# A change to a kernel

A Trainium2 kernel in raw Bass. Each change is traced through the code before it is run; then its result is given, and at the end why.

## The inputs

From the reference program:

~~~python
kernel_name = 'mk_gnn_preln_d1_gnn_r32_8086b9'
_drawn_inputs = setup_inputs
def setup_inputs(seed: int=0):
    np.random.seed(seed)
    _w = jnp.asarray
    def _rec_inputs():
        import jax
        import jax.numpy as jnp
        _gk = jax.random.key(seed)
        x = -0.000202 + 1 * jax.random.normal(jax.random.fold_in(_gk, 1), (50000, 128), jnp.float32)
        src = jax.random.randint(jax.random.fold_in(_gk, 2), (50000,), 0, 50000, jnp.int32)
        dst = jax.random.randint(jax.random.fold_in(_gk, 3), (50000,), 0, 50000, jnp.int32)
        _o = jnp.argsort(dst, stable=True)
        src = src[_o]
        dst = dst[_o]
        edge_attr_64 = 0.000155561 + 1.00019 * jax.random.normal(jax.random.fold_in(_gk, 11), (50000, 64), jnp.float32)
        return (x, src, dst, edge_attr_64)
    x, src, dst, edge_attr_64 = _rec_inputs()
    def _L0_gnn_setup():
        import jax, jax.numpy as jnp
        import numpy as np
        N_NODES, N_EDGES = (50000, 18750)
        NODE_DIM, EDGE_DIM = (128, 64)
        H, HD = (4, 32)
        key = jax.random.key(seed)
        k = jax.random.split(key, 6)
        node_features = jax.random.normal(k[0], (N_NODES, NODE_DIM), jnp.float32)
        edge_indices = jax.random.randint(k[1], (2, N_EDGES), 0, N_NODES, jnp.int32)
        edge_features = jax.random.normal(k[2], (N_EDGES, EDGE_DIM), jnp.float32)
        W_node = jax.random.normal(k[3], (H * HD, NODE_DIM), jnp.float32) / np.sqrt(NODE_DIM).astype(np.float32)
        W_edge = jax.random.normal(k[4], (H * HD, EDGE_DIM), jnp.float32) / np.sqrt(EDGE_DIM).astype(np.float32)
        a = jax.random.normal(k[5], (H, 3 * HD), jnp.float32)
        return {'node_features': node_features, 'edge_indices': edge_indices, 'edge_features': edge_features, 'W_node': W_node, 'W_edge': W_edge, 'a': a}
    _L0_gnn_all = _L0_gnn_setup()
    _L0_gnn_in = {k: v for k, v in _L0_gnn_all.items() if k in ('W_node', 'W_edge', 'a')}
    del _L0_gnn_all
    return {'x': x, 'src': src, 'dst': dst, 'edge_attr_64': edge_attr_64, 'L0_gnn_W_node': _L0_gnn_in['W_node'], 'L0_gnn_W_edge': _L0_gnn_in['W_edge'], 'L0_gnn_a': _L0_gnn_in['a']}
def setup_inputs(seed=0):
    import zlib
    import numpy as np
    out = dict(_drawn_inputs(seed))
    spreads = {}
    factors = {}
    for name, (base, spread) in spreads.items():
        noise = np.random.default_rng([zlib.crc32(name.encode()), seed]).standard_normal(out[name].shape)
        drawn = base * np.exp(spread * noise) if base else spread * noise
        out[name] = jnp.asarray(drawn.astype(out[name].dtype))
    for name, factor in factors.items():
        out[name] = (out[name] * factor).astype(out[name].dtype)
    return out
~~~

## The kernel

This version passes the check below. Parts that the changes do not touch are left out, as marked.

~~~python
import itertools
import numpy as np
import concourse.bass as bass
from concourse import mybir
from contextlib import ExitStack
LOOP = 15
class Step:
    def __init__(self, turn, at):
        self.turn, self.at = turn, at
    def __add__(self, n):
        return Step(self.turn, self.at + n)
    def value(self, scale=1, plus=0):
        const = scale * self.at + plus
        return const if self.turn is None else self.turn * (LOOP * scale) + const
    def turns(self, ring, scale=1, plus=0):
        const = scale * (self.at // ring) + plus
        return const if self.turn is None else self.turn * (LOOP // ring * scale) + const
def general_path(nc, x, src, dst, edge, out, flag, w_h, w_tgt, w_edge, ident, ones, ring, banks):
    f32, i32 = mybir.dt.float32, mybir.dt.int32
    ALU, ACT, AX = mybir.AluOpType, mybir.ActivationFunctionType, mybir.AxisListType
    N, D = x.shape
    E, K = edge.shape
    H = w_tgt.shape[1]
    HD = D // H
    HC = D + H
    EPS = 1e-5
    NEWTON = 3
    GT = 125
    TILES = E // GT
    assert TILES * GT == E and N == E
    node_table = nc.dram_tensor("node_table_scratch", (N, HC + H), f32, kind="Internal").ap()
    max_table = nc.dram_tensor("max_table_scratch", (N, H), f32, kind="Internal").ap()
    sum_table = nc.dram_tensor("sum_table_scratch", (N, H + 1), f32, kind="Internal").ap()
    edge_scratch = nc.dram_tensor("edge_scratch", (E, K), f32, kind="Internal").ap()
    ctx = ExitStack()
    with ctx:
        used = 0
        def tile(width):
            nonlocal used
            used += width
            return ring[0:GT, used - width:used]
        def sem(name):
            return ctx.enter_context(nc.semaphore(name))
        rows, centred, squares, relu, relu_T = tile(D), tile(D), tile(D), tile(D), ring[0:D, 4 * D:4 * D + GT]
        used += D
        total, mean, square_sum, variance, rstd, root = (tile(1) for _ in range(6))
# ... lines 47 to 52 left out
        z_a, z_b, att, positive, tile_max, old_max, new_max = (tile(H) for _ in range(7))
# ... lines 54 to 72 left out
        def applies(engine):
            return engine.If(engine.value_load(flag[0:1, 0:1], min_val=0, max_val=1) < 1)
# ... lines 75 to 118 left out
            def gather(tile, table, ids, gathered):
                gp.indirect_dma_start(out=tile, out_offset=None, in_=table,
                                      in_offset=bass.IndirectOffsetOnAxis(ap=ids, axis=0)).then_inc(gathered, 16)
            def scatter(table, tile, ids, written):
                gp.indirect_dma_start(out=table, out_offset=bass.IndirectOffsetOnAxis(ap=ids, axis=0), in_=tile,
                                      in_offset=None).then_inc(written, 16)
# ... lines 125 to 154 left out
            def same_destination(t, steps, k):
                nc.vector.tensor_copy(dst_f, dst_id).then_inc(steps, 1)
                nc.vector.tensor_copy(dst_fs, dst_ids).then_inc(steps, 1)
                dve.wait_ge(steps, k(2))
                nc.vector.tensor_scalar(equal, dst_fs, dst_f, None, ALU.is_equal).then_inc(steps, 1)
# ... lines 160 to 264 left out
        def _(pe):
            with applies(pe):
# ... lines 267 to 272 left out
                with pe.Fori(0, TILES) as t:
# ... lines 274 to 277 left out
                    pe.wait_ge(spread_ready, t + 1)
                    nc.tensor.matmul(p_a[0:GT, 0:H * GT], ones[0:GT, 0:GT], spread, start=True, stop=True).then_inc(spread_done, 1)
                with pe.Fori(0, TILES) as t:
                    pe.wait_ge(b_exp, t + 1)
                    nc.tensor.matmul(p_a[0:GT, 0:H + 1], equal, ex, start=True, stop=True).then_inc(b_summed, 1)
                with pe.Fori(0, TILES) as t:
                    pe.wait_ge(c_message, t + 1)
                    nc.tensor.matmul(p_a[0:GT, 0:D], equal, message, start=True, stop=True).then_inc(c_summed, 1)
def gat_layer(nc, x, src, dst, edge, w_node, w_edge, att, out):
    f32, i32, bf16 = mybir.dt.float32, mybir.dt.int32, mybir.dt.bfloat16
    ALU, ACT, AX = mybir.AluOpType, mybir.ActivationFunctionType, mybir.AxisListType
    N, D = x.shape
    E, K = edge.shape
    H = att.shape[0]
    HD = D // H
    EPS = 1e-5
    NEWTON = 3
    P = 128
    NT = 100
    UNITS = N // NT
    GU = 4
    STEPS = UNITS // GU
    GB = 5
    BU = GU * GB
    BATCHES = STEPS // GB
    UH = BU * H
    LONG = 3 * GB
    BR = LONG // GB
    SHORT = 5
    TURNED, MULTIPLIED, WEIGHED, SUMMED = 1, 2, 2 * GB, 2 * GB + 1
    COPIED, STORED = SUMMED + 1, SUMMED + 2
    AHEAD = 3
    HC = D + H
    UC, UP = 4, UNITS // 4
    BL = 125
    NB = E // BL
    BP, BC = 100, NB // 100
    assert UNITS * NT == N and STEPS * GU == UNITS and BATCHES * GB == STEPS and NB * BL == E
    assert UC * UP == UNITS and BP * BC == NB and 2 * K == P and D == P and N == E
    start_scratch = nc.dram_tensor("window_start_scratch", (UNITS,), i32, kind="Internal").ap()
    flag_scratch = nc.dram_tensor("same_as_before_scratch", (UNITS, H, P + 1), f32, kind="Internal").ap()
    rel_scratch = nc.dram_tensor("relative_node_scratch", (UNITS * P,), bf16, kind="Internal").ap()
    ctx = ExitStack()
    with ctx:
        def sb(name, shape, dt=f32):
            return ctx.enter_context(nc.sbuf_tensor(name, shape, dt))
        def pb(name, shape, dt=f32):
            return ctx.enter_context(nc.psum_tensor(name, shape, dt))
        def sem(name):
            return ctx.enter_context(nc.semaphore(name))
        ident = sb("ident", [P, P])
# ... lines 329 to 331 left out
        node_number = sb("node_number", [NT, 1])
# ... lines 333 to 337 left out
        w_h = sb("w_h", [D, HC])
        w_tgt = sb("w_tgt", [D, H])
        w_edge2 = sb("w_edge2", [P, 2, H])
# ... lines 341 to 352 left out
        hs = sb("hs", [P, BR, BU, HC])
        o = sb("o", [NT, GB, GU, D])
        mask = sb("mask", [P, SHORT, GU, NT])
        rel_row = sb("rel_row", [NT, GB, GU, P], bf16)
        maskT = sb("maskT", [NT, BR, BU, P], bf16)
        moments = sb("moments", [P, BR, BU, 2, 2, 3])
        wcol = sb("wcol", [P, BR, BU, H])
        rstd = sb("rstd", [P, BR, BU, 2])
# ... lines 361 to 386 left out
        ef = sb("ef", [P, GB, GU, K])
        efT = sb("efT", [P, SHORT, 2, P])
# ... lines 389 to 391 left out
        rsT = sb("rsT", [D, SHORT, GU, P])
        rnT = sb("rnT", [D, SHORT, GU, NT])
# ... lines 394 to 396 left out
        tgt = sb("tgt", [NT, BU, H])
# ... lines 398 to 400 left out
        z_src = sb("z_src", [P, BU, H])
        z_tgt = sb("z_tgt", [P, BU, H])
        z_a = sb("z_a", [P, BU, H])
# ... lines 404 to 419 left out
        wrow = sb("wrow", [UH, P])
        p_src = pb("p_src", [P, GU, P])
        p_node = pb("p_node", [P, 512])
        p_z = pb("p_z", [P, 512])
        p_misc = pb("p_misc", [P, 512])
        p_h = pb("p_h", [P, 2, 512])
        p_out = pb("p_out", [P, GU, D])
        p_att = pb("p_att", [P, 512])
        pn = p_node[:, 0:GU * NT].rearrange("p (u n) -> p u n", u=GU)
        pe_T = p_misc[:, 0:2 * P].rearrange("p (q e) -> p q e", q=2)
        ph = p_h[:, :, 0:2 * HC].rearrange("p b (u c) -> p b u c", u=2)
        p_edge = p_att[:, 0:BR * UH].rearrange("p (b u h) -> p b u h", b=BR, u=BU)
        p_tgt = p_att[0:NT, BR * UH:(BR + 1) * UH].rearrange("p (u h) -> p u h", u=BU)
        p_z3 = p_z[:, 0:3 * UH].rearrange("p (u k h) -> p u k h", u=BU, k=3)
        pz_T = p_z[0:UH, 3 * UH:3 * UH + P]
        pw_c = p_z[:, 3 * UH + P:4 * UH + P].rearrange("p (u h) -> p u h", u=BU)
# ... lines 436 to 449 left out
        edge_loaded = [sem(f"edge_loaded{i}") for i in range(GB)]
# ... lines 451 to 454 left out
        src_T, node_T, edge_T, maskT_ready = sem("src_T"), sem("node_T"), sem("edge_T"), sem("maskT_ready")
        src_T_sb, node_T_sb, edge_T_sb = sem("src_T_sb"), sem("node_T_sb"), sem("edge_T_sb")
        h_done, h_sb, tgt_done, edge_done = sem("h_done"), sem("h_sb"), sem("tgt_done"), sem("edge_done")
# ... lines 458 to 460 left out
        tgt_steps, tgt3_ready, z3_done = sem("tgt_steps"), sem("tgt3_ready"), sem("z3_done")
        z_steps, z_ready, z_T, flag_steps = sem("z_steps"), sem("z_ready"), sem("z_T"), sem("flag_steps")
        max_steps, mseg_ready, diff_ready = sem("max_steps"), sem("mseg_ready"), sem("diff_ready")
        em_ready, ex_ready = sem("em_ready"), sem("ex_ready")
        sum_steps, wrow_ready, w_T, w_col = sem("sum_steps"), sem("wrow_ready"), sem("w_T"), sem("w_col")
        held_steps, held_ready, held_summed, holds_ready = (sem("held_steps"), sem("held_ready"), sem("held_summed"),
                                                            sem("holds_ready"))
        windows = ExitStack()
        windows_path = windows.enter_context(nc.Block())
        def pipeline(engine, step):
            head, last = STORED + LONG - 1, STEPS + STORED
            turns = (STEPS - 1 - head) // LOOP
            for t in range(head):
                step(Step(None, t), t)
            with engine.Fori(0, turns) as turn:
                for t in range(head, head + LOOP):
                    step(Step(turn, t), t)
            for t in range(head + turns * LOOP, last):
                step(Step(None, t), t)
        def within(s, at_least=0):
            return s.turn is not None or at_least <= s.at < STEPS
        def wait(engine, semaphore, value):
            if not isinstance(value, int) or value > 0:
                engine.wait_ge(semaphore, value)
        def place(s):
            return (s.at // GB) % BR, slice(s.at % GB * GU, s.at % GB * GU + GU)
        @windows_path.sync
# ... lines 488 to 529 left out
            def step(t, at):
                for s in ([t + n for n in range(AHEAD)] if t.turn is None and at == 0 else []) + [t + AHEAD]:
                    if within(s):
                        load_rows(s)
                        load_nodes(s)
                        load_edges(s)
                        if s.at % GB == 0:
                            load_flags(s)
                s = t + -STORED
                if within(s):
                    sp.wait_ge(out_ready, s.value(1, 1))
                    sp.dma_start(out[bass.ds(s.value(GU * NT), GU * NT), :].rearrange("(u n) d -> n u d", u=GU),
                                 o[:, s.at % GB, :, :]).then_inc(out_stored[s.at % GB], 16)
# ... lines 543 to 577 left out
            def step(t, at):
                if t.turn is None and at == 0:
                    for k in range(3):
                        gather(t + k)
                if within(t + 3):
                    gather(t + 3)
            pipeline(gp, step)
        @windows_path.vector
        def _(dve):
# ... lines 587 to 653 left out
            def statistics(s, chain):
                b, us = place(s)
                dve.wait_ge(src_gathered[s.at % GB], s.turns(GB, 16 * GU, 16 * GU))
                flat = moments[:, b, :, :, :, :].rearrange("p u a c m -> p u a (c m)")
                for i, u in enumerate(range(us.start, us.stop)):
                    nc.vector.bn_stats(flat[:, u, 0, :], xs[:, s.at % GB, i, :]).then_inc(stats_raw, 1)
                    next(chain, None)
                dve.wait_ge(node_loaded[s.at % LONG], s.turns(LONG, 16, 16))
                for u in range(us.start, us.stop):
                    nc.vector.bn_stats(flat[0:NT, u, 1, :], xn[:, b, u, :]).then_inc(stats_raw, 1)
                    next(chain, None)
            def means(s):
                b, us = place(s)
                half = moments[:, b, us, :, :, :]
                wait(dve, node_relu, s.value(1, 1 - SHORT))
                dve.wait_ge(stats_raw, s.value(2 * GU, 2 * GU))
                nc.vector.scalar_tensor_tensor(negmean2[:, s.at % SHORT, :, :], half[:, :, :, 0, 1], -1.0, half[:, :, :, 1, 1],
                                               ALU.mult, ALU.subtract).then_inc(means_ready, 1)
            def masks(s):
                b, us = place(s)
                wait(dve, sums_done, s.value(1, 1 - SHORT))
                nc.vector.tensor_tensor(mask[:, s.at % SHORT, :, :], node_iota[:, :].unsqueeze(1).broadcast_to([P, GU, NT]),
                                        rel_col[:, bass.ds(s.value(GU), GU)].unsqueeze(2).broadcast_to([P, GU, NT]),
                                        ALU.is_equal).then_inc(mask_ready, 1)
            def row_masks(s):
                b, us = place(s)
                dve.wait_ge(rel_loaded[s.at % GB], s.turns(GB, 16, 16))
                wait(dve, z3_done, s.turns(GB, 1, 1 - BR))
                nc.vector.tensor_scalar(maskT[:, b, us, :], rel_row[:, s.at % GB, :, :], node_number[:, 0:1], None,
                                        ALU.is_equal).then_inc(maskT_ready, 1)
            def weigh(s):
                b, us = place(s)
                dve.wait_ge(w_col, s.turns(GB, 1, 1))
                wait(dve, sums_done, s.value(1, 1 - SHORT))
                nc.vector.tensor_tensor(v[:, s.at % SHORT, :, :].rearrange("p u (h j) -> p u h j", h=H),
                                        hs[:, b, us, 0:D].rearrange("p u (h j) -> p u h j", h=H),
                                        wcol[:, b, us, :].unsqueeze(3).broadcast_to([P, GU, H, HD]),
                                        ALU.mult).then_inc(v_ready, 1)
            def batch_of(s):
                return (s.at // GB) % BR, s.turns(GB)
            def variances(s):
                b, _ = batch_of(s)
                half = moments[:, b, :, :, :, :]
                k = lambda n: s.turns(GB, 4 + 3 * NEWTON, n)
                dve.wait_ge(means_ready, s.turns(GB, GB, GB))
                nc.vector.tensor_tensor(r4[:, :, :], half[:, :, :, 0, 1], half[:, :, :, 1, 1], ALU.subtract).then_inc(rstd_steps, 1)
                nc.vector.tensor_tensor(var4[:, :, :], half[:, :, :, 0, 2], half[:, :, :, 1, 2], ALU.add).then_inc(rstd_steps, 1)
                yield
                dve.wait_ge(rstd_steps, k(2))
                nc.vector.tensor_tensor(r4[:, :, :], r4[:, :, :], r4[:, :, :], ALU.mult).then_inc(rstd_steps, 1)
                nc.vector.tensor_scalar(var4[:, :, :], var4[:, :, :], 4.0 / D, 4.0 * EPS, ALU.mult, ALU.add).then_inc(rstd_steps, 1)
                yield
                dve.wait_ge(rstd_steps, k(4))
                nc.vector.tensor_tensor(var4[:, :, :], var4[:, :, :], r4[:, :, :], ALU.add).then_inc(var4_ready, 1)
                yield
                dve.wait_ge(var4_ready, s.turns(GB, 1, 1))
                nc.vector.tensor_scalar(rstd[:, b, :, :].bitcast(i32), var4[:, :, :].bitcast(i32), -0.5, float(0x5F3759DF),
                                        ALU.mult, ALU.add).then_inc(guess_ready, 1)
            def inverse_deviations(s):
                b, _ = batch_of(s)
                r = rstd[:, b, :, :]
                k = lambda n: s.turns(GB, 4 + 3 * NEWTON, n)
                dve.wait_ge(guess_ready, s.turns(GB, 1, 1))
                for i in range(NEWTON):
                    nc.vector.tensor_tensor(r4[:, :, :], r, r, ALU.mult).then_inc(rstd_steps, 1)
                    yield
                    dve.wait_ge(rstd_steps, k(5 + 3 * i))
                    nc.vector.scalar_tensor_tensor(r4[:, :, :], r4[:, :, :], -0.5, var4[:, :, :], ALU.mult, ALU.mult).then_inc(rstd_steps, 1)
                    yield
                    dve.wait_ge(rstd_steps, k(6 + 3 * i))
                    nc.vector.scalar_tensor_tensor(r, r4[:, :, :], 1.5, r, ALU.add, ALU.mult).then_inc(rstd_steps, 1)
                    yield
                    dve.wait_ge(rstd_steps, k(7 + 3 * i))
            def targets(s):
                b, _ = batch_of(s)
                dve.wait_ge(tgt_done, s.turns(GB, GB, GB))
                wait(dve, z3_done, s.turns(GB))
                k = lambda n: s.turns(GB, 5, n)
                nc.vector.tensor_tensor(tgt[:, :, :], p_tgt, rstd[0:NT, b, :, 1].unsqueeze(2).broadcast_to([NT, BU, H]),
                                        ALU.mult).then_inc(tgt_steps, 1)
                dve.wait_ge(h_sb, s.turns(GB, GB, GB))
                nc.vector.tensor_tensor(z_src[:, :, :], hs[:, b, :, D:HC], rstd[:, b, :, 0].unsqueeze(2).broadcast_to([P, BU, H]),
                                        ALU.mult).then_inc(z_steps, 1)
                yield
                dve.wait_ge(tgt_steps, k(1))
                nc.vector.tensor_copy(tgt3[:, :, 0, :], tgt[:, :, :]).then_inc(tgt_steps, 1)
                dve.wait_ge(edge_done, s.turns(GB, GB, GB))
                dve.wait_ge(z_steps, s.turns(GB, 4, 1))
                nc.vector.tensor_tensor(z_a[:, :, :], z_src[:, :, :], p_edge[:, b, :, :], ALU.add).then_inc(z_steps, 1)
                yield
                dve.wait_ge(tgt_steps, k(2))
                nc.vector.tensor_tensor(tgt_rest[:, :, :], tgt[:, :, :], tgt3[:, :, 0, :], ALU.subtract).then_inc(tgt_steps, 1)
                yield
                dve.wait_ge(tgt_steps, k(3))
                nc.vector.tensor_copy(tgt3[:, :, 1, :], tgt_rest[:, :, :]).then_inc(tgt_steps, 1)
                yield
                dve.wait_ge(tgt_steps, k(4))
                nc.vector.tensor_tensor(tgt_rest2[:, :, :], tgt_rest[:, :, :], tgt3[:, :, 1, :], ALU.subtract).then_inc(tgt_steps, 1)
                yield
                dve.wait_ge(tgt_steps, k(5))
                nc.vector.tensor_copy(tgt3[:, :, 2, :], tgt_rest2[:, :, :]).then_inc(tgt3_ready, 1)
            def attention(s):
                b, _ = batch_of(s)
                k = lambda n: s.turns(GB, 4, n)
                dve.wait_ge(z3_done, s.turns(GB, 1, 1))
                nc.vector.tensor_reduce(z_tgt[:, :, :], p_z3.rearrange("p u k h -> p u h k"), axis=AX.X, op=ALU.add).then_inc(z_steps, 1)
                yield
                dve.wait_ge(z_steps, k(3))
                nc.vector.tensor_tensor(z_b[:, :, :], z_a[:, :, :], z_tgt[:, :, :], ALU.add).then_inc(z_steps, 1)
                yield
                dve.wait_ge(z_steps, k(4))
                wait(dve, z_T, s.turns(GB))
                nc.vector.scalar_tensor_tensor(z_l[:, :, :], z_b[:, :, :], 0.2, z_b[:, :, :], ALU.mult, ALU.max).then_inc(z_ready, 1)
            def segments(s):
                b, _ = batch_of(s)
                dve.wait_ge(flags_loaded[b], s.turns(LONG, 16, 16))
                nc.vector.tensor_scalar(isend[:, :], flags[:, b, 1:P + 1], -1.0, 1.0, ALU.mult, ALU.add).then_inc(flag_steps, 1)
                nc.vector.tensor_tensor_scan(cfwd[:, :], flags[:, b, 0:P], ones[0:UH, :], 0.0, ALU.mult, ALU.add).then_inc(flag_steps, 1)
            def maxima(s):
                b, _ = batch_of(s)
                k = lambda n: s.turns(GB, 2, n)
                dve.wait_ge(z_T, s.turns(GB, 1, 1))
                nc.vector.tensor_tensor_scan(mfwd[:, :], flags[:, b, 0:P], pz_T, 0.0, ALU.mult, ALU.max).then_inc(max_steps, 1)
                yield
                dve.wait_ge(max_steps, k(1))
                dve.wait_ge(flag_steps, k(1))
                nc.vector.tensor_tensor(mend[:, :], mfwd[:, :], isend[:, :], ALU.mult).then_inc(max_steps, 1)
                yield
                dve.wait_ge(max_steps, k(2))
                wait(dve, em_ready, s.turns(GB))
                nc.vector.tensor_tensor_scan(mseg[:, ::-1], flags[:, b, 1:P + 1][:, ::-1], mend[:, ::-1], 0.0,
                                             ALU.mult, ALU.max).then_inc(mseg_ready, 1)
                yield
                dve.wait_ge(mseg_ready, s.turns(GB, 1, 1))
                wait(dve, ex_ready, s.turns(GB))
                nc.vector.tensor_tensor(diff[:, :], pz_T, mseg[:, :], ALU.subtract).then_inc(diff_ready, 1)
            def normalise(s):
                b, _ = batch_of(s)
                k = lambda n: s.turns(GB, 6, n)
                dve.wait_ge(ex_ready, s.turns(GB, 1, 1))
                nc.vector.tensor_tensor_scan(sfwd[:, :], flags[:, b, 0:P], ex[:, :], 0.0, ALU.mult, ALU.add).then_inc(sum_steps, 1)
                dve.wait_ge(em_ready, s.turns(GB, 1, 1))
                dve.wait_ge(flag_steps, s.turns(GB, 2, 2))
                nc.vector.scalar_tensor_tensor(rest[:, :], cfwd[:, :], float(E), em[:, :], ALU.subtract, ALU.mult).then_inc(sum_steps, 1)
                yield
                dve.wait_ge(sum_steps, k(2))
                nc.vector.tensor_tensor(den[:, :], sfwd[:, :], rest[:, :], ALU.subtract).then_inc(sum_steps, 1)
                yield
                dve.wait_ge(sum_steps, k(3))
                nc.vector.tensor_tensor(dend[:, :], den[:, :], isend[:, :], ALU.mult).then_inc(sum_steps, 1)
                yield
                dve.wait_ge(sum_steps, k(4))
                nc.vector.tensor_tensor_scan(dseg[:, ::-1], flags[:, b, 1:P + 1][:, ::-1], dend[:, ::-1], 0.0,
                                             ALU.mult, ALU.add).then_inc(sum_steps, 1)
                yield
                dve.wait_ge(sum_steps, k(5))
                nc.vector.reciprocal(rden[:, :], dseg[:, :]).then_inc(sum_steps, 1)
                yield
                dve.wait_ge(sum_steps, k(6))
                wait(dve, w_T, s.turns(GB))
                nc.vector.tensor_tensor(wrow[:, :], ex[:, :], rden[:, :], ALU.mult).then_inc(wrow_ready, 1)
            def weight_columns(s):
                b, _ = batch_of(s)
                dve.wait_ge(w_T, s.turns(GB, 1, 1))
                nc.vector.tensor_tensor(wcol[:, b, :, :], pw_c, rstd[:, b, :, 0].unsqueeze(2).broadcast_to([P, BU, H]),
                                        ALU.mult).then_inc(w_col, 1)
            def step(t, at):
                g = at % GB
                last_batch = t + -GB
                closing = at >= GB and within(last_batch + -g)
                ended = at >= 2 * GB and within(last_batch + -GB + -g)
                chain = iter(())
                if ended and g == 0:
                    weight_columns(last_batch + -GB)
                if closing and g != 1:
                    chain = (inverse_deviations, None, attention, maxima, normalise)[g](last_batch)
                if within(t):
                    statistics(t, chain)
                    means(t)
                    if g == 0 and at > 0 and within(t + GB):
                        nc.vector.tensor_copy(idx[:, (at // GB + 1) % BR, :],
                                              src_col[:, bass.ds(t.turns(GB, BU, BU), BU)]).then_inc(idx_ready, 1)
                    if g == GB - 1:
                        chain = itertools.chain(chain, variances(t))
                    if closing and g == 1:
                        chain = targets(last_batch)
                    next(chain, None)
                    row_masks(t)
                    next(chain, None)
                elif closing and g == 1:
                    chain = targets(last_batch)
                if closing and g == 1:
                    segments(last_batch)
                for _ in chain:
                    pass
                if within(t + -WEIGHED):
                    masks(t + -WEIGHED)
                    weigh(t + -WEIGHED)
            pipeline(dve, step)
        @windows_path.scalar
        def _(act):
            def relu_rows(s):
                b, us = place(s)
                act.wait_ge(means_ready, s.value(1, 1))
                wait(act, src_T, s.value(1, 1 - SHORT))
                for i, u in enumerate(range(us.start, us.stop)):
                    last = nc.scalar.activation(rs[:, s.at % SHORT, i, :], xs[:, s.at % GB, i, :], ACT.Relu, scale=2.0, bias=negmean2[:, s.at % SHORT, i, 0:1])
                last.then_inc(src_relu, 1)
                wait(act, node_T, s.value(1, 1 - SHORT))
                for i, u in enumerate(range(us.start, us.stop)):
                    last = nc.scalar.activation(rn[:, s.at % SHORT, i, :], xn[:, b, u, :], ACT.Relu, scale=2.0, bias=negmean2[0:NT, s.at % SHORT, i, 1:2])
                last.then_inc(node_relu, 1)
            def step(t, at):
                g = at % GB
                if at >= GB and within(t + -GB + -g) and g == 3:
                    act.wait_ge(mseg_ready, t.turns(GB))
                    wait(act, wrow_ready, t.turns(GB, 1, -1))
                    nc.scalar.activation(em[:, :], mseg[:, :], ACT.Exp, scale=-1.0).then_inc(em_ready, 1)
                    act.wait_ge(diff_ready, t.turns(GB))
                    nc.scalar.activation(ex[:, :], diff[:, :], ACT.Exp).then_inc(ex_ready, 1)
                if within(t):
                    relu_rows(t)
                s = t + -COPIED
                if within(s):
                    act.wait_ge(sums_done, s.value(1, 1))
                    wait(act, out_stored[s.at % GB], s.turns(GB, 16))
                    nc.scalar.copy(o[:, s.at % GB, :, :], p_out[0:NT, :, :]).then_inc(out_ready, 1)
                s = t + -MULTIPLIED
                if within(s):
                    b, us = place(s)
                    act.wait_ge(h_done, s.value(1, 1))
                    wait(act, v_ready, s.value(1, 1 - LONG))
                    nc.scalar.copy(hs[:, b, us, :].rearrange("p (q u) c -> p q u c", q=2), ph).then_inc(h_sb, 1)
                s = t + -TURNED
                if within(s):
                    act.wait_ge(edge_T, s.value(1, 1))
                    wait(act, edge_done, s.value(1, 1 - SHORT))
                    nc.scalar.copy(efT[:, s.at % SHORT, :, :], pe_T).then_inc(edge_T_sb, 1)
                    act.wait_ge(src_T, s.value(1, 1))
                    wait(act, h_done, s.value(1, 1 - SHORT))
                    nc.scalar.copy(rsT[:, s.at % SHORT, :, :], p_src[:, :, :]).then_inc(src_T_sb, 1)
                    act.wait_ge(node_T, s.value(1, 1))
                    wait(act, tgt_done, s.value(1, 1 - SHORT))
                    nc.scalar.copy(rnT[:, s.at % SHORT, :, :], pn).then_inc(node_T_sb, 1)
            pipeline(act, step)
        @windows_path.tensor
        def _(pe):
            pe.wait_ge(const_ready, 1)
            pe.wait_ge(pivots_cast, 1)
            for c in range(BC):
                last = nc.tensor.matmul(p_node[0:UP, c * BP:(c + 1) * BP], pivot[:, c:c + 1].broadcast_to([BP, UP]),
                                        ident[0:BP, 0:BP], start=True, stop=True)
            last.then_inc(pivots_spread, 1)
            pe.wait_ge(att_blocks, 3)
            nc.tensor.transpose(p_h[:, 0, 0:D], w_node_sb[:, :], ident[:, :])
# ... lines 909 to 913 left out
            for c in range(UC):
                last = nc.tensor.transpose(p_z[:, c * UP:(c + 1) * UP],
                                           src_winf[:, c, :], ident[0:UP, 0:UP])
            last.then_inc(src_turned, 1)
            pe.wait_ge(rel_ready, 1)
            for c in range(UC):
                last = nc.tensor.transpose(p_src[:, :, :].rearrange("p u e -> p (u e)")[:, c * UP:(c + 1) * UP],
                                           dst_rel[:, c, :], ident[0:UP, 0:UP])
            last.then_inc(rel_turned, 1)
            pe.wait_ge(held_ready, 1)
            nc.tensor.matmul(p_node[0:1, 0:1], held[:, :], ones[0:UP, 0:1], start=True, stop=True).then_inc(held_summed, 1)
            pe.wait_ge(w_ready, 4)
            pe.wait_ge(cols_ready, 2)
            pe.wait_ge(holds_ready, 1)
            def sums(s):
                b, us = place(s)
                wait(pe, out_ready, s.value())
                pe.wait_ge(node_loaded[s.at % LONG], s.turns(LONG, 16, 16))
                pe.wait_ge(v_ready, s.value(1, 1))
                for i, u in enumerate(range(us.start, us.stop)):
                    nc.tensor.matmul(p_out[0:NT, i, :], ident[0:NT, 0:NT], xn[:, b, u, :], start=True, stop=False)
                    last = nc.tensor.matmul(p_out[0:NT, i, :], mask[:, s.at % SHORT, i, :], v[:, s.at % SHORT, i, :], start=False, stop=True)
                last.then_inc(sums_done, 1)
            def products(s):
                b, us = place(s)
                pe.wait_ge(src_T_sb, s.value(1, 1))
                wait(pe, h_sb, s.value())
                for i in range(GU):
                    last = nc.tensor.matmul(ph[:, i // 2, i % 2, :], rsT[:, s.at % SHORT, i, :], w_h[:, :], start=True, stop=True)
                last.then_inc(h_done, 1)
                pe.wait_ge(edge_T_sb, s.value(1, 1))
                wait(pe, tgt_steps, s.turns(GB, 5, -4))
                wait(pe, z_steps, s.turns(GB, 4, -2))
                for q in range(2):
                    u = us.start + 2 * q
                    last = nc.tensor.matmul(p_edge[:, b, u:u + 2, :], efT[:, s.at % SHORT, q, :], w_edge2[:, :, :],
                                            start=True, stop=True)
                last.then_inc(edge_done, 1)
                pe.wait_ge(node_T_sb, s.value(1, 1))
                for i, u in enumerate(range(us.start, us.stop)):
                    last = nc.tensor.matmul(p_tgt[:, u, :], rnT[:, s.at % SHORT, i, :], w_tgt[:, :], start=True, stop=True)
                last.then_inc(tgt_done, 1)
            def transposes(s):
                b, us = place(s)
                pe.wait_ge(edge_loaded[s.at % GB], s.turns(GB, 16 * GU, 16 * GU))
                wait(pe, edge_T_sb, s.value())
                for q in range(2):
                    last = nc.tensor.transpose(pe_T[:, q, :], ef[:, s.at % GB, 2 * q:2 * q + 2, :].rearrange("p u k -> p (u k)"),
                                               ident[:, :])
                last.then_inc(edge_T, 1)
                pe.wait_ge(src_relu, s.value(1, 1))
                wait(pe, src_T_sb, s.value())
                for i in range(GU):
                    last = nc.tensor.transpose(p_src[:, i, :], rs[:, s.at % SHORT, i, :], ident[:, :])
                last.then_inc(src_T, 1)
                pe.wait_ge(node_relu, s.value(1, 1))
                wait(pe, node_T_sb, s.value())
                for i in range(GU):
                    last = nc.tensor.transpose(pn[:, i, :], rn[:, s.at % SHORT, i, :], ident[0:NT, 0:NT])
                last.then_inc(node_T, 1)
            def step(t, at):
                g = at % GB
                batch = at >= GB and within(t + -GB + -g)
                b = (at // GB - 1) % BR
                if batch and g == 2:
                    pe.wait_ge(tgt3_ready, t.turns(GB))
                    pe.wait_ge(maskT_ready, t.turns(GB, GB))
                    wait(pe, w_col, t.turns(GB, 1, -1))
                    for u in range(BU):
                        last = nc.tensor.matmul(p_z3[:, u, :, :], maskT[:, b, u, :], tgt3[:, u, :, :], start=True, stop=True)
                    last.then_inc(z3_done, 1)
                if within(t + -MULTIPLIED):
                    products(t + -MULTIPLIED)
                if within(t + -TURNED):
                    transposes(t + -TURNED)
                if within(t + -SUMMED):
                    sums(t + -SUMMED)
                if batch and g == 2:
                    pe.wait_ge(z_ready, t.turns(GB))
                    nc.tensor.transpose(pz_T, z_l[:, :, :].rearrange("p u h -> p (u h)"), ident[:, :]).then_inc(z_T, 1)
                if batch and g == 4:
                    pe.wait_ge(wrow_ready, t.turns(GB))
                    nc.tensor.transpose(pw_c.rearrange("p u h -> p (u h)"), wrow[:, :], ident[0:UH, 0:UH]).then_inc(w_T, 1)
            pipeline(pe, step)
        windows.close()
        general_path(nc, x, src, dst, edge, out, windows_hold, w_h[:, :], w_tgt[:, :], w_edge2[:, 0, :], ident, ones,
                     hs[:, :, :, :].rearrange("p b u c -> p (b u c)"), (p_node, p_misc))
_INS = ['x', 'src', 'dst', 'edge_attr_64', 'L0_gnn_W_node', 'L0_gnn_W_edge', 'L0_gnn_a']
def kernel(**inputs):
    import numpy as _np
    import concourse.bacc as _bacc
    from concourse import mybir as _mybir
    from concourse.bass_utils import run_bass_kernel_spmd as _run
    nc = _bacc.Bacc("TRN2", target_bir_lowering=False, num_devices=1)
    arrays, args = {}, []
    for name in _INS:
        a = _np.ascontiguousarray(inputs[name])
        arrays[f"in_{name}_dram"] = a
        args.append(nc.dram_tensor(f"in_{name}_dram", a.shape, _mybir.dt.from_np(a.dtype), kind="ExternalInput").ap())
    out = nc.dram_tensor("out_0_dram", arrays["in_x_dram"].shape, _mybir.dt.float32, kind="ExternalOutput").ap()
    gat_layer(nc, *args, out)
    r = _run(nc, [arrays], core_ids=[0])
    return r.results[0]["out_0_dram"]
~~~

## The check

Each version is built for the chip and then run in the instruction-level simulator with its race detector on. The run must end, and the outputs must be finite and agree with the reference within bounds. A version can fail by a data race, a semaphore race, a deadlock, NaN or inf, wrong values, a read of memory that it has not written, or a refusal by the build. The simulator fills memory that was never written with NaN and refuses most reads of bytes that still belong to an earlier tile.

## Change 1, to the kernel above

~~~diff
--- before.py
+++ after.py
@@ -3,7 +3,7 @@
 import concourse.bass as bass
 from concourse import mybir
 from contextlib import ExitStack
-LOOP = 15
+LOOP = 20
 class Step:
     def __init__(self, turn, at):
         self.turn, self.at = turn, at
@@ -301,10 +301,10 @@
     BU = GU * GB
     BATCHES = STEPS // GB
     UH = BU * H
-    LONG = 3 * GB
+    LONG = 4 * GB
     BR = LONG // GB
-    SHORT = 5
-    TURNED, MULTIPLIED, WEIGHED, SUMMED = 1, 2, 2 * GB, 2 * GB + 1
+    SHORT = 4
+    TURNED, TURNED_OUT, MULTIPLIED, HELD, WEIGHED, SUMMED = 0, 1, 2, 3, 3 * GB - 1, 3 * GB
     COPIED, STORED = SUMMED + 1, SUMMED + 2
     AHEAD = 3
     HC = D + H
@@ -354,7 +354,7 @@
         o = sb("o", [NT, GB, GU, D])
         mask = sb("mask", [P, SHORT, GU, NT])
         rel_row = sb("rel_row", [NT, GB, GU, P], bf16)
-        maskT = sb("maskT", [NT, BR, BU, P], bf16)
+        maskT = sb("maskT", [NT, 2, BU, P], bf16)
         moments = sb("moments", [P, BR, BU, 2, 2, 3])
         wcol = sb("wcol", [P, BR, BU, H])
         rstd = sb("rstd", [P, BR, BU, 2])
@@ -421,15 +421,14 @@
         p_src = pb("p_src", [P, GU, P])
         p_node = pb("p_node", [P, 512])
         p_z = pb("p_z", [P, 512])
-        p_misc = pb("p_misc", [P, 512])
         p_h = pb("p_h", [P, 2, 512])
         p_out = pb("p_out", [P, GU, D])
-        p_att = pb("p_att", [P, 512])
+        p_att = pb("p_att", [P, 2, 512])
         pn = p_node[:, 0:GU * NT].rearrange("p (u n) -> p u n", u=GU)
-        pe_T = p_misc[:, 0:2 * P].rearrange("p (q e) -> p q e", q=2)
+        pe_T = p_h[:, :, 2 * HC:2 * HC + P]
         ph = p_h[:, :, 0:2 * HC].rearrange("p b (u c) -> p b u c", u=2)
-        p_edge = p_att[:, 0:BR * UH].rearrange("p (b u h) -> p b u h", b=BR, u=BU)
-        p_tgt = p_att[0:NT, BR * UH:(BR + 1) * UH].rearrange("p (u h) -> p u h", u=BU)
+        p_edge = p_att[:, :, 0:UH].rearrange("p b (u h) -> p b u h", u=BU)
+        p_tgt = p_att[0:NT, :, UH:2 * UH].rearrange("p b (u h) -> p b u h", u=BU)
         p_z3 = p_z[:, 0:3 * UH].rearrange("p (u k h) -> p u k h", u=BU, k=3)
         pz_T = p_z[0:UH, 3 * UH:3 * UH + P]
         pw_c = p_z[:, 3 * UH + P:4 * UH + P].rearrange("p (u h) -> p u h", u=BU)
@@ -468,8 +467,8 @@
         windows = ExitStack()
         windows_path = windows.enter_context(nc.Block())
         def pipeline(engine, step):
-            head, last = STORED + LONG - 1, STEPS + STORED
-            turns = (STEPS - 1 - head) // LOOP
+            head, last = LONG + HELD + 1, STEPS + STORED + 1
+            turns = (STEPS - GB - head) // LOOP
             for t in range(head):
                 step(Step(None, t), t)
             with engine.Fori(0, turns) as turn:
@@ -678,8 +677,8 @@
             def row_masks(s):
                 b, us = place(s)
                 dve.wait_ge(rel_loaded[s.at % GB], s.turns(GB, 16, 16))
-                wait(dve, z3_done, s.turns(GB, 1, 1 - BR))
-                nc.vector.tensor_scalar(maskT[:, b, us, :], rel_row[:, s.at % GB, :, :], node_number[:, 0:1], None,
+                wait(dve, z3_done, s.turns(GB, 1, -1))
+                nc.vector.tensor_scalar(maskT[:, b % 2, us, :], rel_row[:, s.at % GB, :, :], node_number[:, 0:1], None,
                                         ALU.is_equal).then_inc(maskT_ready, 1)
             def weigh(s):
                 b, us = place(s)
@@ -729,7 +728,7 @@
                 dve.wait_ge(tgt_done, s.turns(GB, GB, GB))
                 wait(dve, z3_done, s.turns(GB))
                 k = lambda n: s.turns(GB, 5, n)
-                nc.vector.tensor_tensor(tgt[:, :, :], p_tgt, rstd[0:NT, b, :, 1].unsqueeze(2).broadcast_to([NT, BU, H]),
+                nc.vector.tensor_tensor(tgt[:, :, :], p_tgt[:, b % 2, :, :], rstd[0:NT, b, :, 1].unsqueeze(2).broadcast_to([NT, BU, H]),
                                         ALU.mult).then_inc(tgt_steps, 1)
                 dve.wait_ge(h_sb, s.turns(GB, GB, GB))
                 nc.vector.tensor_tensor(z_src[:, :, :], hs[:, b, :, D:HC], rstd[:, b, :, 0].unsqueeze(2).broadcast_to([P, BU, H]),
@@ -739,7 +738,7 @@
                 nc.vector.tensor_copy(tgt3[:, :, 0, :], tgt[:, :, :]).then_inc(tgt_steps, 1)
                 dve.wait_ge(edge_done, s.turns(GB, GB, GB))
                 dve.wait_ge(z_steps, s.turns(GB, 4, 1))
-                nc.vector.tensor_tensor(z_a[:, :, :], z_src[:, :, :], p_edge[:, b, :, :], ALU.add).then_inc(z_steps, 1)
+                nc.vector.tensor_tensor(z_a[:, :, :], z_src[:, :, :], p_edge[:, b % 2, :, :], ALU.add).then_inc(z_steps, 1)
                 yield
                 dve.wait_ge(tgt_steps, k(2))
                 nc.vector.tensor_tensor(tgt_rest[:, :, :], tgt[:, :, :], tgt3[:, :, 0, :], ALU.subtract).then_inc(tgt_steps, 1)
@@ -756,6 +755,7 @@
                 b, _ = batch_of(s)
                 k = lambda n: s.turns(GB, 4, n)
                 dve.wait_ge(z3_done, s.turns(GB, 1, 1))
+                wait(dve, w_T, s.turns(GB))
                 nc.vector.tensor_reduce(z_tgt[:, :, :], p_z3.rearrange("p u k h -> p u h k"), axis=AX.X, op=ALU.add).then_inc(z_steps, 1)
                 yield
                 dve.wait_ge(z_steps, k(3))
@@ -768,6 +768,7 @@
                 b, _ = batch_of(s)
                 dve.wait_ge(flags_loaded[b], s.turns(LONG, 16, 16))
                 nc.vector.tensor_scalar(isend[:, :], flags[:, b, 1:P + 1], -1.0, 1.0, ALU.mult, ALU.add).then_inc(flag_steps, 1)
+                yield
                 nc.vector.tensor_tensor_scan(cfwd[:, :], flags[:, b, 0:P], ones[0:UH, :], 0.0, ALU.mult, ALU.add).then_inc(flag_steps, 1)
             def maxima(s):
                 b, _ = batch_of(s)
@@ -817,16 +818,29 @@
                 dve.wait_ge(w_T, s.turns(GB, 1, 1))
                 nc.vector.tensor_tensor(wcol[:, b, :, :], pw_c, rstd[:, b, :, 0].unsqueeze(2).broadcast_to([P, BU, H]),
                                         ALU.mult).then_inc(w_col, 1)
+                yield
             def step(t, at):
                 g = at % GB
-                last_batch = t + -GB
-                closing = at >= GB and within(last_batch + -g)
-                ended = at >= 2 * GB and within(last_batch + -GB + -g)
-                chain = iter(())
-                if ended and g == 0:
-                    weight_columns(last_batch + -GB)
-                if closing and g != 1:
-                    chain = (inverse_deviations, None, attention, maxima, normalise)[g](last_batch)
+                closing = at >= GB and within(t + -GB + -g)
+                ended = at >= 2 * GB and within(t + -2 * GB + -g)
+                begins, ends = [], []
+                if closing:
+                    if g == 0:
+                        begins.append(inverse_deviations(t + -GB))
+                    if g == 2:
+                        ends.append(targets(t + -GB))
+                    if g == 3:
+                        ends.append(segments(t + -GB))
+                    if g == 4:
+                        ends.append(attention(t + -GB))
+                if ended:
+                    if g == 1:
+                        begins.append(maxima(t + -2 * GB))
+                    if g == 3:
+                        begins.append(normalise(t + -2 * GB))
+                    if g == 4:
+                        ends.append(weight_columns(t + -2 * GB))
+                chain = itertools.chain(*begins)
                 if within(t):
                     statistics(t, chain)
                     means(t)
@@ -834,20 +848,18 @@
                         nc.vector.tensor_copy(idx[:, (at // GB + 1) % BR, :],
                                               src_col[:, bass.ds(t.turns(GB, BU, BU), BU)]).then_inc(idx_ready, 1)
                     if g == GB - 1:
-                        chain = itertools.chain(chain, variances(t))
-                    if closing and g == 1:
-                        chain = targets(last_batch)
+                        ends.append(variances(t))
+                    chain = itertools.chain(chain, *ends)
                     next(chain, None)
                     row_masks(t)
                     next(chain, None)
-                elif closing and g == 1:
-                    chain = targets(last_batch)
-                if closing and g == 1:
-                    segments(last_batch)
+                else:
+                    chain = itertools.chain(chain, *ends)
+                if within(t + -WEIGHED):
+                    masks(t + -WEIGHED)
                 for _ in chain:
                     pass
                 if within(t + -WEIGHED):
-                    masks(t + -WEIGHED)
                     weigh(t + -WEIGHED)
             pipeline(dve, step)
         @windows_path.scalar
@@ -865,11 +877,11 @@
                 last.then_inc(node_relu, 1)
             def step(t, at):
                 g = at % GB
-                if at >= GB and within(t + -GB + -g) and g == 3:
-                    act.wait_ge(mseg_ready, t.turns(GB))
-                    wait(act, wrow_ready, t.turns(GB, 1, -1))
+                if at >= 2 * GB and within(t + -2 * GB + -g) and g == 2:
+                    act.wait_ge(mseg_ready, t.turns(GB, 1, -1))
+                    wait(act, wrow_ready, t.turns(GB, 1, -2))
                     nc.scalar.activation(em[:, :], mseg[:, :], ACT.Exp, scale=-1.0).then_inc(em_ready, 1)
-                    act.wait_ge(diff_ready, t.turns(GB))
+                    act.wait_ge(diff_ready, t.turns(GB, 1, -1))
                     nc.scalar.activation(ex[:, :], diff[:, :], ACT.Exp).then_inc(ex_ready, 1)
                 if within(t):
                     relu_rows(t)
@@ -878,13 +890,13 @@
                     act.wait_ge(sums_done, s.value(1, 1))
                     wait(act, out_stored[s.at % GB], s.turns(GB, 16))
                     nc.scalar.copy(o[:, s.at % GB, :, :], p_out[0:NT, :, :]).then_inc(out_ready, 1)
-                s = t + -MULTIPLIED
+                s = t + -HELD
                 if within(s):
                     b, us = place(s)
                     act.wait_ge(h_done, s.value(1, 1))
                     wait(act, v_ready, s.value(1, 1 - LONG))
                     nc.scalar.copy(hs[:, b, us, :].rearrange("p (q u) c -> p q u c", q=2), ph).then_inc(h_sb, 1)
-                s = t + -TURNED
+                s = t + -TURNED_OUT
                 if within(s):
                     act.wait_ge(edge_T, s.value(1, 1))
                     wait(act, edge_done, s.value(1, 1 - SHORT))
@@ -934,33 +946,41 @@
                     nc.tensor.matmul(p_out[0:NT, i, :], ident[0:NT, 0:NT], xn[:, b, u, :], start=True, stop=False)
                     last = nc.tensor.matmul(p_out[0:NT, i, :], mask[:, s.at % SHORT, i, :], v[:, s.at % SHORT, i, :], start=False, stop=True)
                 last.then_inc(sums_done, 1)
+            def bank_of_h(t):
+                s = t + -MULTIPLIED
+                if within(s):
+                    pe.wait_ge(src_T_sb, s.value(1, 1))
+                    wait(pe, h_sb, s.value())
+                if within(t + -1):
+                    pe.wait_ge(edge_T_sb, (t + -1).value(1, 1))
+                elif t.at > 0 and within(s):
+                    pe.wait_ge(edge_T_sb, STEPS)
+                if within(s):
+                    for i in range(GU):
+                        last = nc.tensor.matmul(ph[:, i // 2, i % 2, :], rsT[:, s.at % SHORT, i, :], w_h[:, :], start=True, stop=True)
+                    last.then_inc(h_done, 1)
+                if within(t):
+                    wait(pe, h_sb, (t + -MULTIPLIED).value())
+                    pe.wait_ge(edge_loaded[t.at % GB], t.turns(GB, 16 * GU, 16 * GU))
+                    for q in range(2):
+                        last = nc.tensor.transpose(pe_T[:, q, :], ef[:, t.at % GB, 2 * q:2 * q + 2, :].rearrange("p u k -> p (u k)"),
+                                                   ident[:, :])
+                    last.then_inc(edge_T, 1)
             def products(s):
                 b, us = place(s)
-                pe.wait_ge(src_T_sb, s.value(1, 1))
-                wait(pe, h_sb, s.value())
-                for i in range(GU):
-                    last = nc.tensor.matmul(ph[:, i // 2, i % 2, :], rsT[:, s.at % SHORT, i, :], w_h[:, :], start=True, stop=True)
-                last.then_inc(h_done, 1)
                 pe.wait_ge(edge_T_sb, s.value(1, 1))
-                wait(pe, tgt_steps, s.turns(GB, 5, -4))
-                wait(pe, z_steps, s.turns(GB, 4, -2))
+                wait(pe, tgt_steps, s.turns(GB, 5, -9))
+                wait(pe, z_steps, s.turns(GB, 4, -6))
                 for q in range(2):
                     u = us.start + 2 * q
-                    last = nc.tensor.matmul(p_edge[:, b, u:u + 2, :], efT[:, s.at % SHORT, q, :], w_edge2[:, :, :],
+                    last = nc.tensor.matmul(p_edge[:, b % 2, u:u + 2, :], efT[:, s.at % SHORT, q, :], w_edge2[:, :, :],
                                             start=True, stop=True)
                 last.then_inc(edge_done, 1)
                 pe.wait_ge(node_T_sb, s.value(1, 1))
                 for i, u in enumerate(range(us.start, us.stop)):
-                    last = nc.tensor.matmul(p_tgt[:, u, :], rnT[:, s.at % SHORT, i, :], w_tgt[:, :], start=True, stop=True)
+                    last = nc.tensor.matmul(p_tgt[:, b % 2, u, :], rnT[:, s.at % SHORT, i, :], w_tgt[:, :], start=True, stop=True)
                 last.then_inc(tgt_done, 1)
             def transposes(s):
-                b, us = place(s)
-                pe.wait_ge(edge_loaded[s.at % GB], s.turns(GB, 16 * GU, 16 * GU))
-                wait(pe, edge_T_sb, s.value())
-                for q in range(2):
-                    last = nc.tensor.transpose(pe_T[:, q, :], ef[:, s.at % GB, 2 * q:2 * q + 2, :].rearrange("p u k -> p (u k)"),
-                                               ident[:, :])
-                last.then_inc(edge_T, 1)
                 pe.wait_ge(src_relu, s.value(1, 1))
                 wait(pe, src_T_sb, s.value())
                 for i in range(GU):
@@ -973,31 +993,35 @@
                 last.then_inc(node_T, 1)
             def step(t, at):
                 g = at % GB
-                batch = at >= GB and within(t + -GB + -g)
-                b = (at // GB - 1) % BR
-                if batch and g == 2:
+                closing = at >= GB and within(t + -GB + -g)
+                ended = at >= 2 * GB and within(t + -2 * GB + -g)
+                b = (at // GB - 1) % 2
+                if closing and g == 3:
                     pe.wait_ge(tgt3_ready, t.turns(GB))
                     pe.wait_ge(maskT_ready, t.turns(GB, GB))
-                    wait(pe, w_col, t.turns(GB, 1, -1))
+                    wait(pe, diff_ready, t.turns(GB, 1, -1))
+                    wait(pe, w_col, t.turns(GB, 1, -2))
                     for u in range(BU):
                         last = nc.tensor.matmul(p_z3[:, u, :, :], maskT[:, b, u, :], tgt3[:, u, :, :], start=True, stop=True)
                     last.then_inc(z3_done, 1)
+                if within(t + -SUMMED):
+                    sums(t + -SUMMED)
+                bank_of_h(t)
                 if within(t + -MULTIPLIED):
                     products(t + -MULTIPLIED)
                 if within(t + -TURNED):
                     transposes(t + -TURNED)
-                if within(t + -SUMMED):
-                    sums(t + -SUMMED)
-                if batch and g == 2:
+                if ended and g == 3:
+                    pe.wait_ge(wrow_ready, t.turns(GB, 1, -1))
+                    nc.tensor.transpose(pw_c.rearrange("p u h -> p (u h)"), wrow[:, :], ident[0:UH, 0:UH]).then_inc(w_T, 1)
+                if closing and g == 4:
                     pe.wait_ge(z_ready, t.turns(GB))
+                    wait(pe, w_col, t.turns(GB, 1, -1))
                     nc.tensor.transpose(pz_T, z_l[:, :, :].rearrange("p u h -> p (u h)"), ident[:, :]).then_inc(z_T, 1)
-                if batch and g == 4:
-                    pe.wait_ge(wrow_ready, t.turns(GB))
-                    nc.tensor.transpose(pw_c.rearrange("p u h -> p (u h)"), wrow[:, :], ident[0:UH, 0:UH]).then_inc(w_T, 1)
             pipeline(pe, step)
         windows.close()
         general_path(nc, x, src, dst, edge, out, windows_hold, w_h[:, :], w_tgt[:, :], w_edge2[:, 0, :], ident, ones,
-                     hs[:, :, :, :].rearrange("p b u c -> p (b u c)"), (p_node, p_misc))
+                     hs[:, :, :, :].rearrange("p b u c -> p (b u c)"), (p_node, p_att[:, 0, :]))
 _INS = ['x', 'src', 'dst', 'edge_attr_64', 'L0_gnn_W_node', 'L0_gnn_W_edge', 'L0_gnn_a']
 def kernel(**inputs):
     import numpy as _np
~~~

### Trace

1. The diff, in order.
- LOOP 15→20, LONG 15→20 (BR 3→4), SHORT 5→4; stage distances become TURNED 0, TURNED_OUT 1, MULTIPLIED 2, HELD 3, WEIGHED 14, SUMMED 15, COPIED 16, STORED 17.
- `maskT` gets 2 batch slots. `p_misc` goes; `p_att` becomes two banks; `pe_T` moves into the two `p_h` banks.
- `pipeline` has head 24, last STEPS+18, and new turns.
- VectorE: `row_masks` wait, `b % 2` reads, `w_T` wait in `attention`, generator `segments` and `weight_columns`, new schedule.
- ScalarE: exponentials at g==2 one batch later; `hs` copy at t-3, turned copies at t-1.
- TensorE: `bank_of_h`, new waits in `products`, new z3, w_T and z_T places, `sums` earlier.
- `general_path` receives `p_att[:, 0, :]`.

2. PSUM space. Banks: p_src 1, p_node 1, p_z 1, p_h 2, p_out 1, p_att 2, total 8. With HC=132, `ph` takes columns 0:264 of each p_h bank and `pe_T` takes 264:392, within 512. p_z ends at 240+128+80=448. It fits.

3. SBUF. `hs` gains 10560 B per partition, while `maskT` loses 5120 and the SHORT rings lose more. Several declarations are left out, so no total is formed. Whether left-out setup lines name `p_misc` or a 2-D `p_att` cannot be seen either.

4. Loop bounds. STEPS=125, turns=(125-5-24)//20=4, so the loop covers t=24..103. The deepest lag gives at=24-17=7, and the farthest lead read is t+5=108. Every `within` that returns true inside the loop is justified. 20 is a multiple of 5, 4 and LONG, so slots and parity repeat. Last is 143: the final `weigh` is at t=138, `sums` at 139, the copy at 140, the store at 141.

5. Does 2-slot `maskT` get overwritten? Batch B writes slot B%2 after `wait(dve, z3_done, s.turns(GB, 1, -1))`, i.e. z3 of B-2 is done, issued by TensorE at step 5(B-1)+3. The reader's b is `(at // GB - 1) % 2`, the same batch parity. Closed.

6. p_att. Batch B writes bank B%2 after tgt_steps ≥ 5B-9 = 5(B-2)+1 (p_tgt of B-2 read) and z_steps ≥ 4B-6 = 4(B-2)+2 (p_edge of B-2 read). VectorE reads after tgt_done ≥ 5B+5, and the edge products precede the target products on TensorE, whose matmuls complete in order. Batch B+1 uses the other bank. Ordered at bank level.

7. p_z. z3 of B+1, at step 5(B+2)+3, waits diff_ready ≥ B+1 (pz_T of B read) and w_col ≥ B (pw_c of B-1 read). The pw_c transpose of B follows at the end of that step. `attention(B+1)` reads p_z3 after z3_done ≥ B+2 and w_T ≥ B+1, so that transpose is over. The next pz_T write waits z_ready ≥ B+2 and w_col ≥ B+1. All bank users alternate under waits.

8. Chain schedule. Batch B: targets at VectorE step 5B+7 needs h_sb ≥ 5B+5, which ScalarE gives at its step 5B+7 after `relu_rows`, whose means were already issued. Attention is at 5B+9, z_T at TensorE 5B+9, maxima at 5B+11, exponentials at 5B+12 with mseg_ready ≥ B+1, normalise at 5B+13, w_T at TensorE 5B+13, weight_columns at 5B+14 and `weigh(5B)` at 5B+14, after the chain. z_steps keeps two from targets and then two from attention. `segments(B+1)` rewrites `isend` and `cfwd` after normalise's last read of them has been waited on. No cycle appears.

9. SHORT=4 rings. negmean2 waits node_relu ≥ s-3; rs waits src_T ≥ s-3; rsT waits h_done ≥ s-3; efT waits edge_done ≥ s-3; mask and v wait sums_done ≥ s-3. Each means user s-4 is finished, and each is produced at least two steps before. `hs` waits v_ready ≥ s-19, so user s-20 has been weighed. Closed.

10. p_h, write of ph over a reader. At step t TensorE waits src_T_sb ≥ t-1, h_sb ≥ t-2 and edge_T_sb ≥ t. ScalarE has then copied h of t-3 and edge of t-1, so both reads of the banks are over before h(t-2) is written. At t=126 the `elif` waits edge_T_sb ≥ 125. Safe, and reachable: ScalarE step t supplies both from TensorE step t-1.

11. p_h, is the transpose into `pe_T` ordered with the read of `ph`? For t=30, TensorE issues h(28), with `last.then_inc(h_done, 1)` reaching 29. It then executes `wait(pe, h_sb, (t + -MULTIPLIED).value())`, which asks for h_sb ≥ 28. That is the value already met before the h matmuls, and it covers the copy of h(27) only. TensorE next waits `edge_loaded[0]` and transposes ef(30) into columns 264:392 of both p_h banks.

12. The reader of h(28) is ScalarE at step 31: `act.wait_ge(h_done, s.value(1, 1))` asks for 29, already met when the last h matmul ends. v_ready ≥ 9 is old. The copy reads columns 0:264 of both banks on all 128 partitions. Its wait on edge_T ≥ 31 comes only later in the same step.

13. Could something earlier order them? Before that copy ScalarE runs step 30's turned copies (edge_T, src_T, node_T ≥ 30, all from TensorE step 29), `relu_rows(31)` (means_ready ≥ 32, src_T and node_T ≥ 28) and the out copy of 15 (sums_done ≥ 16, TensorE step 30, before `bank_of_h`). Means(31) on VectorE follows VectorE step 30, whose waits need at most z3_done, w_T or z_T of earlier steps, tgt_done and edge_done from step 29 or earlier, and sums_done of older steps. None needs edge_T(30) or anything TensorE issues after it. If the ef load lands late, the transposes overlap the copy.

14. The bytes differ, yet the banks and all four quadrants are the same. The Trainium skill (PSUM page) states that a TensorE write and a ScalarE read in one bank × quadrant at once is a collision even at disjoint columns, and that guards must be by bank × quadrant, not by address. In the old code `pe_T` had its own bank, so this pair is new.

15. Timing. ScalarE has two turned copies and eight activations between releasing TensorE and reading, so the overlap may not happen in simulated time. It remains unordered by any semaphore, on every step from t=2 on.

16. `p_att[:, 0, :]` is a one-bank [P, 512] view handed to the general path, the same shape as the old `p_misc`.

17. Weighing. Rings, masks, p_z, p_att and the schedule close. The open place is p_h: edge transposes of t against ScalarE's copy of h(t-2) in the same two banks, ordered by nothing. The forecast is a race report for a PSUM bank conflict, with some doubt whether the detector judges banks by order or by simulated overlap.

Verdict before the run: it fails with a data race (chance of passing: 35 in 100).

### Result

The version failed with a data race.

~~~text
PsumBankConflict: PSUM bank conflict (core 0): Activation READ(p_h) and the earlier PE WRITE(p_h) both use PSUM bank 3, partitions 0-31, and nothing orders them: the earlier instruction is PE instruction #42 and engine Activation is only synchronized with PE instructions through #41.
Prior Instruction I-11087 :  PE Matmult wait:S[edge_loaded2]>=64 out=[dt.float32@p_h_set+264:[[1024, 128], [1, 128]]] in=[dt.float32@ident_set:[[128, 128], [1, 128]], dt.float32@ef_set+512:[[1280, 128], [1, 128]]] start_tensor_calc=True stop_tensor_calc=True is_transpose=True tile_size=(128, 128) tile_position=(0, 0) 
Current Instruction I-9244 : ACT TensorCopy wait:S[h_done]>=1 out=[dt.float32@hs_set:[[10560, 128], [1, 528]]] in=[dt.float32@p_h_set:[[1024, 128], [512, 2], [1, 264]]]  update:S[h_sb]++1
~~~

## Trying a fix

Steps 11 to 14 found it: PE #42, waiting `edge_loaded2` >= 64, transposes `ef` of step 2 to `p_h`+264; Activation, waiting `h_done` >= 1, copies h(0), synchronized through #41. The copy must first wait for `edge_T` of its step minus 1.

~~~diff
--- before.py
+++ after.py
@@ -895,4 +895,6 @@
                     b, us = place(s)
                     act.wait_ge(h_done, s.value(1, 1))
+                    if within(t + -TURNED_OUT):
+                        act.wait_ge(edge_T, (t + -TURNED_OUT).value(1, 1))
                     wait(act, v_ready, s.value(1, 1 - LONG))
                     nc.scalar.copy(hs[:, b, us, :].rearrange("p (q u) c -> p q u c", q=2), ph).then_inc(h_sb, 1)
~~~

At ScalarE step t the new wait asks `edge_T` >= t, so the transposes issued behind h(t-3) have finished; the next writes of `p_h` wait for both copies. TensorE step t-1 needs only copies from ScalarE steps up to t-1, so no cycle arises. At t=126 and 127 no transposes remain and the guard omits the wait. The left-out load waits stay a risk, since the first stop came early. Chance of passing: 82 in 100.

The patched version passed the check.

The passing run confirms the ordering of `p_h`; the patched version was not run on a chip. It cures the fault: every copy of `ph` now waits for the edge transposes issued behind its products, where such transposes remain. It gives up the overlap of that copy with those transposes, and no part of the change is taken back.

## Why change 1 failed

Accesses of two engines to PSUM need ordering by bank × quadrant, not by address: the checker's message and the Trainium skill's PSUM page both say so. Before the change, `pe_T` had a bank of its own, `p_misc`, so no edge transpose touched the banks that ScalarE's copy of `ph` reads. A chip could be harmed: the page gives error 1004 and mostly wrong data for colliding reads, if the two overlap in time. No chip run is shown.

The trace in hindsight. The forecast was right. Steps 11 to 13 decided it, and the message shows their pair at t=2, the first trip that step 15 names ("on every step from t=2 on"). Step 15 counts "two turned copies and eight activations" and omits the output copy, which also sits there from ScalarE's step 16 (TensorE's t=15) on, and the two exponentials at ScalarE's steps with g == 2 once `at` has reached 2 * GB. Its "every step from t=2 on" ends at t=124, the last step that transposes `ef`. The result settles step 17's doubt: the checker judges by order, in the words "nothing orders them". Step 4's "t+5=108" is too far, though it harms nothing: `within(t + GB)` is read only at `g == 0`, last at t=100 in the loop, which gives 105, and the loads' and gather's t+3 reaches 106. Both are below 125. Step 3 leaves unseen declarations and setup lines open without resting on them; the pass of the patched version shows that they held in the simulator.

To carry over. When a PSUM view comes to share a bank × quadrant with another view, check that every pair of accesses to it by two different engines is ordered one way or the other, whatever columns they touch. A reader that waits only for the write of its own columns is not ordered with a write issued behind that one, unless that write waits for the read.
